# A change to a kernel

A Trainium2 kernel in raw Bass. Each change is traced through the code before it is run; then its result is given, and at the end why.

## The inputs

From the reference program:

~~~python
kernel_name = 'mk_xattn_ffn_d1_seqx_r4_17b2b6'
~~~

The reference program's inputs, by name, type and shape:

~~~text
x: float32 [1, 2048, 256]
ctx_1024: float32 [1, 1601, 256]
L0_xattn_w1: float32 [256, 1024]
L0_xattn_b1: float32 [1024]
L0_xattn_w2: float32 [1024, 256]
L0_xattn_b2: float32 [256]
L0_xattn_g1: float32 [256]
L0_xattn_beta1: float32 [256]
L0_xattn_g2: float32 [256]
L0_xattn_beta2: float32 [256]
L0_xattn_g3: float32 [256]
L0_xattn_beta3: float32 [256]
L0_ffn_wg: float32 [8, 256]
L0_ffn_w1: float32 [8, 512, 256]
L0_ffn_w3: float32 [8, 512, 256]
L0_ffn_w2: float32 [8, 256, 512]
~~~

## The kernel

This version passes the check below. Parts that the changes do not touch are left out, as marked.

~~~python
import numpy as np
import concourse.bass as bass
from concourse import mybir
from contextlib import ExitStack
F32, F16, U32, I32 = mybir.dt.float32, mybir.dt.float16, mybir.dt.uint32, mybir.dt.int32
ALU = mybir.AluOpType
ACT = mybir.ActivationFunctionType
X = mybir.AxisListType.X
P = 128
S, D = 2048, 256
L = 1601
DFF = 1024
NE, NI = 8, 512
TOP = 2
NT = S // P
KD = D // P
NZ = -(-L // P)
ZR = L - (NZ - 1) * P
KF = DFF // P
KI = NI // P
CH = 4 * P
TB = 4
NB = NT // TB
def full_tiles(blocks):
    return -(-(blocks * TB * TOP * P - NE * (P - 1)) // P)
PHASES = ((NB - 2, 0, full_tiles(NB - 2)),
          (NB - 1, full_tiles(NB - 2), full_tiles(NB - 1)),
          (NB, full_tiles(NB - 1), (TOP * S + NE * (P - 1)) // P))
EPS = 1e-5
WS = 64.0
SM = float(D) ** -0.5
MASKED = -60000.0
GS = 1024.0
SELF_SHIFT = -6.0
NP = KD * 2 + KI * D // CH
NJ = (TOP * S + NE * (P - 1)) // P
BL = NT
# ... lines 38 to 44 stand in the diff
def xattn_ffn_moe(nc, x, z, zT, w1, w2, wgT, we, b1, rows, out):
    with ExitStack() as ctx:
        def sb(name, shape, dt=F32):
            return ctx.enter_context(nc.sbuf_tensor(name, shape, dt))
        def sem(name):
            return ctx.enter_context(nc.semaphore(name))
        hrow = nc.dram_tensor("hrow", (S + SPARE * P, 2 * D), F16, kind="Internal").ap()
        ident = sb("ident", [P, P])
        ident16 = sb("ident16", [P, P], F16)
        mask = sb("mask", [P, P], F16)
        tri = sb("tri", [P, P], F16)
        ones = sb("ones", [P, P], F16)
        expo = sb("expo", [P, TB])
        bridge = sb("bridge", [P, 3])
        gap = sb("gap", [P, NJ])
        iota8 = sb("iota8", [P, NE])
        ebase = sb("ebase", [P, NE])
        cuts = sb("cuts", [P, NT])
        cutf = sb("cutf", [P, NT])
        tri8 = sb("tri8", [P, NE, NE])
        jot = sb("jot", [P, NJ])
# ... lines 66 to 72 left out
        arena = sb("arena", [P, NE * NP * 2 * CH], F16)
        ew = arena[:].rearrange("p (n a c) -> p n a c", a=2, c=CH)
        NA = NE * NP * 2 * CH
# ... lines 76 to 81 left out
        FREE0 = -(-NT * (DV + D) // (2 * CH))
        FREE1 = z0 // (2 * CH)
# ... lines 84 to 96 left out
        def row_cols(q, a, c):
            at, w = c * 2 * CH + a * (CH if c < 3 else P), CW[c]
            return prow[:, q, at:at + w]
        def prob_t(q, a, m, r):
            c, k = m // 4, m % 4
            at = q * 2 * NT * P + c * 2 * CH + a * (CH if c < 3 else P) + k * P
            return ph[:r, at:at + P]
        def ybT(u, a, k):
            if u == NB - 1 and a:
                return ph[:, 4096 + k * CH:4096 + (k + 1) * CH]
            return prow[:, k, ROW:ROW + CH] if a else ph[:, k * 2 * NT * P + ROW:k * 2 * NT * P + ROW + CH]
# ... lines 108 to 153 left out
        def q_row(t):
            return stage[:, t % 2, CH:PW].bitcast(F16)[:, :2 * D]
        def inside(buf, at, shape, dt=F32):
            n = int(np.prod(shape[1:]))
            v = buf[:].rearrange("p a b -> p (a b)")[:, at:at + n].bitcast(dt)
# ... lines 159 to 161 left out
        def route(j, at, shape, dt=F32):
            if j == 0:
                return inside(u, at, shape, dt)
            n = int(np.prod(shape[1:]))
            names = " ".join("abc"[:len(shape) - 1])
            return turned[:, at:at + n].bitcast(dt).rearrange(
# ... lines 168 to 178 left out
        def q_home(q, at, shape):
            v = stage[:, q, CH + at:CH + at + int(np.prod(shape[1:]))]
# ... lines 181 to 190 left out
        before = inside(qst, 7 * NJ, [P, NJ], U32)
# ... lines 192 to 206 left out
        def hot_rows(j):
            at = j * TB * TOP * P if j < NB - 1 else 5120
            return ph[:, at:at + TB * TOP * P].rearrange("p (k r) -> p k r", r=P)
# ... lines 210 to 218 left out
        ps = [ctx.enter_context(nc.psum_tensor(f"ps{n}", [P, CH], F32)) for n in range(8)]
        C_CH = -(-L // CH)
        CW = [CH] * (C_CH - 1) + [L - CH * (C_CH - 1)]
        psT = ps[4:6]
        psO = ps[6:8]
        psQ = ps[2:4]
        acc = ps[4:8]
        p16 = probT[:, 1].rearrange("p a t c -> p (a t c)").rearrange("p (s a c) -> p s a c", s=4, a=2)
        names = """vec_in b1_in x_pair x_in0 x_in1 x_in2 x_in3 consts fill_made z_in0 z_in1 z_in2 z_in3 stage_in0 stage_in1 st_hi st_lo
# ... lines 228 to 233 left out
            m_stat m_agg m_var m_rstd m_h m_hhi m_hlo h_t h_tr h_cp h_half r_logit r_lg r_rk r_used r_dl r_exp r_val r_cho r_rank r_run
            h_out x1_out fill_out r_count r_tab r_next r_made r_listed r_list chain links_p
            e_x0 e_x1 e_x2 e_x3 e_a0 e_a1 e_a2 e_a3 e_xtr e_xcp e_up e_sil e_act e_ahi e_alo e_down e_y
# ... lines 237 to 254 left out
        for k in range(KD):
            for a in range(0, DFF, CH):
                pieces.append((w1[k * P:(k + 1) * P, a:a + CH], wide(CH), w1s[:, 0, k, a:a + CH],
                               w1s[:, 1, k, a:a + CH], WS))
# ... lines 259 to 262 left out
        def expert_piece(n):
            return (we[n, :, :] if isinstance(n, int) else we[bass.ds(n, 1), :, :].rearrange("a p c -> p (a c)"),
                    wide(CH), ew[:, n, 0, :], ew[:, n, 1, :], WS)
# ... lines 266 to 273 left out
        def wait(eng, name, n):
            eng.wait_ge(sm[name], n)
# ... lines 276 to 299 left out
        def step_from(i):
            return sum(STEP_PIECES[:i]) + sum(len(CHUNK_PIECES[u]) for t, u in FIRST.items() if t < i)
# ... lines 302 to 306 left out
        def split_chunk(fn, eng, u, f):
            for n, at in enumerate(CHUNK_PIECES[u]):
                if at == f:
                    split_cross(fn, eng, chunk_from(u) + n)
        G_FF = N_SELF + len(cross)
        in_zT = -(-(z0 + 2 * NZ * D) // (2 * CH))
# ... lines 313 to 320 left out
        def rest_place(m):
            n = PLACE_OF[m % PLACES]
            if n < 4:
                return prob[:, 0, n * CH:(n + 1) * CH], f"z_in{n}", 16 * (N_SELF // SLOTS + m // PLACES + 1)
            if n < 6:
                q = (G_FF + n) % 2
                return stage[:, q, :CH], f"stage_in{q}", 16 * ((G_FF - N_SELF + 1 - q) // 2 + 1)
            return prob[:, 1, (n - 6) * CH:(n - 5) * CH], f"x_in{n - 6}", 32
# ... lines 329 to 366 left out
        NG = len(GROUPS)
        LAG = 2
        LAST_OF = [max(n for n, (j, _) in enumerate(GROUPS) if j == b) for b in range(NB)]
        def width_of(parts):
            return sum((TB - t0) * P for _, t0, _ in parts)
        L0_TRANS = {2: 1, 5: 2, 12: 3}
        L0_STATS = {2: 2, 9: 3}
        L0_NORM = {3: 2, 10: 3}
        L0_LOS = {2: 1, 5: 2, 12: 3}
        L0_VLO = {2: 1, 6: 2, 13: 3}
        S_ROWS = {LAST_OF[j] + LAG: j for j in range(NB - 1)}
        S_NORM = {LAST_OF[j] + LAG + 2: j for j in range(NB - 1)}
        FILL_AT = 8
        Q_AT = LAST_OF[2] + 3
        C_EARLY_AT = NG - 3
        SELF_PIECES = {7: 1}
        SELF_PIECES.update({s: 1 + s % 2 for s in range(14, 22)})
        SELF_PIECES.update({s: 2 - s % 2 for s in range(25, 33)})
        SELF_PIECES.update({s: 1 for s in range(33, NG)})
        assert sum(SELF_PIECES.values()) == N_SELF
# ... lines 387 to 394 stand in the diff
            return ps[2 - 2 * k] if u == NB - 1 else psT[k]
        def pv_sum(i):
            return ps[3][:, D:2 * D] if i == NT - 1 else psO[i % 2][:, :D]
        def q_cols(t):
# ... lines 399 to 420 stand in the diff
        def x_bank(n):
            if n < 2:
                return ps[2 - 2 * n][:, D:].bitcast(F16)
            return psT[n % 2][:, D:].bitcast(F16)
        block = ctx.enter_context(nc.Block())
        def store_x1(sp, j, tiles):
            wait(sp, "n_x1", j + 1)
            for n in tiles:
                sp.dma_start(out[n * P:(n + 1) * P, :], y[:, n, :]).then_inc(sm["x1_out"], 16)
        def h_turn(sp, j):
            wait(sp, "m_hlo", j + 1)
            for n in range(2):
                sp.dma_start_transpose(hT[:, 2 * n:2 * n + 2].rearrange("p m a k c -> p (m a k) c"),
                                       hs[:, 2 * n:2 * n + 2].rearrange("p m a d -> p (m a d)")
                                       ).then_inc(sm["h_t"], 16)
        def store_h(sp, j):
            wait(sp, "m_hlo", j + 1)
            sp.dma_start(hrow[j * TB * P:(j + 1) * TB * P, :].rearrange("(m p) c -> p m c", p=P),
                         hs.rearrange("p m a d -> p m (a d)")).then_inc(sm["h_out"], 16)
        @block.sync
        def _(sp):
# ... lines 442 to 486 left out
            for i in range(NT - 1):
# ... lines 488 to 508 left out
                for j, at in enumerate(FIRST_OUT):
                    if i in (at, at + 1):
                        store_x1(sp, j, range(j * TB + 2 * (i - at), j * TB + 2 * (i - at) + 2))
            def act_turn(n):
# ... lines 513 to 515 left out
                wait(sp, "e_alo", n + 1)
# ... lines 517 to 523 left out
            for n in range(NJ):
# ... lines 525 to 528 left out
                if n == H_AT:
# ... lines 530 to 533 left out
        def _(pool):
# ... lines 535 to 631 left out
            def rstd_of(pre, j):
                wait(pool, pre + "var", j + 1)
                g.tensor_tensor(rstd4[:], veps4[:], expo[:], ALU.pow).then_inc(sm[pre + "rstd"], 1)
            def out_scaled(j):
                rstd_of("n_", j)
# ... lines 637 to 671 left out
            def h_norm(j):
                rstd_of("m_", j)
# ... lines 674 to 706 left out
            rstd_of("n_", 2)
# ... lines 708 to 712 left out
            def gather(n):
# ... lines 714 to 718 left out
                wait(pool, "r_list", p + 1)
# ... lines 720 to 737 left out
                    pool.wait_ge(sm[f"e_add{(n - 1) % RING}"], done)
                    if n % RING != 1:
                        pool.wait_ge(sm[f"e_add{(n - 2) % RING}"], done)
                    g.tensor_tensor(gap[:, n:n + 1], expo[:, 0:1], expo[:, 0:1], ALU.mult)
                wait(pool, "e_y", n + 1)
                g.indirect_dma_start(out[:rows_of(p), :], bass.IndirectOffsetOnAxis(ridx[:, n:n + 1], 0),
                                     ys[:, n % RING, :], None, compute_op=ALU.add
                                     ).then_inc(sm[f"e_add{n % RING}"], 16)
            gather(0)
            gather(1)
            rstd_of("m_", 2)
            gather(2)
            gather(3)
            gather(4)
            rstd_of("n_", NB - 1)
            gather(5)
            gates(2)
            weigh(2)
            issued = 6
            for n in range(NJ):
                for _ in range(MOST):
# ... lines 759 to 768 stand in the diff
            add(NJ - 1)
        @block.scalar
        def _(act_):
            a = nc.scalar
            def copy(o, i):
                return a.activation(o, i, ACT.Copy)
            def l0_his(b):
                for k in range(KD):
                    wait(act_, "l0_tr", KD * b + k + 1)
                    copy(yT[:, 0, k, b * TB:(b + 1) * TB, :],
                         ps[2 + k][:].rearrange("p (m t) -> p m t", m=TB)).then_inc(sm["l0_hi"], 1)
                copy(yvh[:, b * TB:(b + 1) * TB, :D], y[:, b * TB:(b + 1) * TB, :]).then_inc(sm["l0_vhi"], 1)
            def c_exps(t, c):
                q, w = t % 2, CW[c]
                act_.wait_ge(sm["c_bias"], t + 1)
                a.activation(row_cols(q, 0, c), ps[c][:, :w], ACT.Exp, bias=nbias[:, q, :], scale=SM)
                a.activation(ps[c][:, :w], ps[c][:, :w], ACT.Exp, bias=nbias[:, q, :], scale=SM,
                             accum_out=esum[:, q, c:c + 1]).then_inc(sm["c_exp"], 1)
            def q_hi(t):
                if t > 2:
                    wait(act_, "s_y", t // TB + 1)
# ... lines 790 to 795 left out
            def s_exps(s):
                w = width_of(GROUPS[s][1])
                wait(act_, "s_scores", s + 1)
                a.activation(p16[:, s % 4, 0, :w], ps[s % 2][:, :w], ACT.Exp, bias=shift[:], scale=SM).then_inc(sm["s_exp"], 1)
                a.activation(ps[s % 2][:, :w], ps[s % 2][:, :w], ACT.Exp, bias=shift[:], scale=SM).then_inc(sm["s_exp"], 1)
# ... lines 801 to 842 left out
            def h_hi(j):
                wait(act_, "m_h", TB * (j + 1))
                if j:
                    wait(act_, "h_out", 16 * j)
                copy(hs[:, :, 0, :], h4).then_inc(sm["m_hhi"], 1)
            def h_copy(j, n):
                wait(act_, "h_tr", 2 * (j - 2) + n + 1)
                copy(hT[:, 2 * n:2 * n + 2].rearrange("p m a k c -> p (m a k c)"),
                     h_bank(j, n)[:].bitcast(F16)).then_inc(sm["h_cp"], 1)
# ... lines 852 to 857 left out
            def ffn(u):
                for f in range(KF):
# ... lines 860 to 864 left out
                    if u == 1 and f == 2:
                        h_hi(0)
                    if u == NB - 1 and f == 2:
                        out_scaled(2)
                    if u > 1:
                        for m in REST_AT[u].get(f, ()):
# ... lines 871 to 882 left out
            h_hi(1)
# ... lines 884 to 893 left out
            def silu(n, q):
                act_.wait_ge(sm["e_up"], n + 1)
                a.activation(sil[:, q, :], ps[2 * q][:], ACT.Silu, scale=1.0 / WS).then_inc(sm["e_sil"], 1)
            def act_hi(n, s):
# ... lines 898 to 900 left out
                copy(arow[:, s, 0, :], ps[2 * (s % 2) + 1][:]).then_inc(sm["e_ahi"], 1)
            def e_step(n, s, nxt=True):
                silu(n, s % 2)
                if nxt:
                    x_copy(n + 1, 1 - s % 2)
                act_hi(n, s)
            def weighted(n, s):
                act_.wait_ge(sm["e_down"], n + 1)
                wait(act_, "r_list", [p for p in range(3) if n >= PHASES[p][1]][-1] + 1)
                if n < RING:
                    wait(act_, "x1_out", 16 * TB * (NB - 2))
                else:
                    act_.wait_ge(sm[f"e_add{s}"], 4 * (n - s))
                a.activation(ys[:, s, :], psO[s % 2][:, :D], ACT.Copy, scale=rgate[:, n:n + 1]).then_inc(sm["e_y"], 1)
            x_copy(0, 0)
            x_copy(1, 1)
            h_hi(2)
            silu(0, 0)
            x_copy(2, 0)
            act_hi(0, 0)
            silu(1, 1)
            h_copy(2, 0)
            act_hi(1, 1)
            x_copy(3, 1)
            h_copy(2, 1)
            for n in range(2, E_LOOP):
# ... lines 927 to 939 stand in the diff
            copy(actT[:, (NJ - 1) % RING, 0].rearrange("p k c -> p (k c)"),
                 last_bank(0)).then_inc(sm["e_lcp"], 1)
        @block.tensor
        def _(pe):
            t = nc.tensor
            def mm3(o, lhs, rhs, first, last):
                for n, (a, b) in enumerate(PARTS):
                    r = t.matmul(o, lhs(a), rhs(b), start=first and n == 0, stop=last and n == 2)
                return r
            def l0_trans(b):
                if b:
                    wait(pe, "l0_lo", KD * b)
                for m in range(TB):
                    wait(pe, "l0_nrm", TB * b + m + 1)
                    for k in range(KD):
                        r = t.transpose(ps[2 + k][:, m * P:(m + 1) * P], y[:, b * TB + m, k * P:(k + 1) * P], ident[:])
                        if m == TB - 1:
                            r.then_inc(sm["l0_tr"], 1)
            def q_trans(t):
                wait(pe, "s_y", t // TB + 1)
# ... lines 960 to 966 left out
            def c_scores(t_, cs, first=False):
# ... lines 968 to 972 left out
                for c in cs:
# ... lines 974 to 986 left out
                    for k in range(KD):
                        r = mm3(ps[c][:, :w], lambda a: qT[:, q, a, k, :],
                                lambda b: zTs[:, b, k, c * CH:c * CH + w], k == 0, k == KD - 1)
# ... lines 990 to 993 left out
            def first_scores():
                for n, (k, a, b) in enumerate(((0, 0, 0), (1, 0, 0), (0, 0, 1), (0, 1, 0), (1, 0, 1), (1, 1, 0))):
# ... lines 996 to 999 left out
                    t.matmul(ps[0][:], yT[:, a, k, 0, :], yT[:, b, k, 0:TB, :], start=n == 0, stop=False)
                t.matmul(ps[0][:, :P], ident16[:], mask[:], start=False, stop=True).then_inc(sm["s_scores"], 1)
            def s_scores(s):
# ... lines 1003 to 1006 left out
                for n, (kt, t0, at) in enumerate(parts):
                    o = ps[s % 2][:, at:at + (TB - t0) * P]
# ... lines 1009 to 1012 left out
                    if diag:
                        r = t.matmul(ps[s % 2][:, at:at + P], ident16[:], mask[:], start=False, stop=True)
                r.then_inc(sm["s_scores"], 1)
            def s_pv(s):
                j, parts = GROUPS[s]
                wait(pe, "s_lo", s + 1)
                for kt, t0, at in parts:
                    wait(pe, "l0_vlo", kt // TB + 1)
                    for m in range(t0, TB):
# ... lines 1022 to 1025 left out
                        hi = p16[:, s % 4, 0, at + (m - t0) * P:at + (m - t0 + 1) * P]
                        lo = p16[:, s % 4, 1, at + (m - t0) * P:at + (m - t0 + 1) * P]
# ... lines 1028 to 1058 left out
            def c_pv(i):
# ... lines 1060 to 1064 left out
                else:
                    pe.wait_ge(sm["c_lo"], C_CH * NT)
                    wait(pe, "r_lg", 2)
# ... lines 1068 to 1107 left out
            def down(u, f):
# ... lines 1109 to 1116 left out
                for m in range(TB):
                    r = mm3(ps[4 + m][:, :D], lambda a: hidT[:, a, g % 4, m * P:(m + 1) * P],
# ... lines 1119 to 1123 left out
            def h_trans(j, half):
                wait(pe, "m_hlo", j + 1)
                if j < NB - 1:
                    pe.wait_ge(sm["c_lo"], C_CH * NT)
                for m in range(2):
                    for a in range(2):
                        for k in range(KD):
                            c = (m * 2 * KD + a * KD + k) * P
                            r = t.transpose(h_bank(j, half)[:].bitcast(F16)[:, c:c + P],
                                            hs[:, 2 * half + m, a, k * P:(k + 1) * P], ident16[:])
                r.then_inc(sm["h_tr"], 1)
            def logits(j):
                if j < 2:
                    wait(pe, "h_t", 32 * (j + 1))
                    pe.wait_ge(sm["c_lo"], C_CH * (AFTER_OF[j + 1] + 2))
                else:
                    wait(pe, "h_cp", min(2 * (j - 1), 3))
                if j == NB - 1:
                    wait(pe, "h_half", 1)
                for m in range(TB):
                    for k in range(KD):
                        r = mm3(lg_cols(j)[:, m * NE:(m + 1) * NE], lambda a: hT[:, m, a, k, :],
                                lambda b: wgs[:, b, k, :], k == 0, k == KD - 1)
                r.then_inc(sm["r_logit"], 1)
            def ranks(j):
                wait(pe, "consts", 25)
                wait(pe, "r_cho", j + 1)
                if j:
                    wait(pe, "r_run", j)
                for m in range(TB):
                    n = j * TB + m
                    o = rk_cols(j)[:, m * NE:(m + 1) * NE]
                    r = t.matmul(o, tri[:], cho[:, n, :], start=True, stop=n == 0)
                    for b in range(m):
                        r = t.matmul(o, ones[:], cho[:, j * TB + b, :], start=False, stop=j == 0 and b == m - 1)
                    if j:
                        r = t.matmul(o, ones[:], run[:, j - 1, :], start=False, stop=True)
                r.then_inc(sm["r_rank"], 1)
            def counts(p):
                wait(pe, "r_run", PHASES[p][0])
                t.matmul(count_cols(p), ones[:], run[:, PHASES[p][0] - 1, :], start=True,
                         stop=True).then_inc(sm["r_count"], 1)
            def make_lists(p):
                wait(pe, "r_made", p + 1)
                n = TB * TOP
                for k in range(pairs_of(p)):
                    r = t.matmul(list_cols(p), hot_rows(k // n)[:, k % n, :],
                                 spread(p)[:, k].rearrange("p a n -> p (a n)"),
                                 start=k == 0, stop=k == pairs_of(p) - 1)
                r.then_inc(sm["r_listed"], 1)
            for i in range(NT - 2):
# ... lines 1175 to 1192 left out
                if u:
                    logits(u - 1)
# ... lines 1195 to 1201 left out
                if u:
                    ranks(u - 1)
# ... lines 1204 to 1212 left out
            logits(1)
# ... lines 1214 to 1219 left out
            ranks(1)
            counts(0)
# ... lines 1222 to 1248 left out
            def e_ups(n, q):
                at = expert[n]
                pe.wait_ge(sm["e_xcp"], n + 1)
                if not (isinstance(n, int) and n < 2):
                    pe.wait_ge(sm["e_alo"], n - 1)
                for h in range(2):
                    for k in range(KD):
                        r = mm3(ps[2 * q + h][:], lambda a: xT[:, q, a * KD + k, :],
                                lambda b: ew[:, at + (k * 2 + h), b, :], k == 0, k == KD - 1)
# ... lines 1258 to 1260 left out
            def e_downs(n, s):
                q = s % 2
                at = expert.pop(n)
# ... lines 1264 to 1269 left out
                for k in range(KI):
                    r = mm3(psO[q][:, :D], lambda a: actT[:, s, a, k, :],
                            lambda b: ew[:, at + (2 * KD + k // 2), b, (k % 2) * D:(k % 2 + 1) * D],
# ... lines 1273 to 1277 left out
            up(3, 6)
            make_lists(0)
            down(3, 4)
            up(3, 7)
            down(3, 5)
            down(3, 6)
            wait(pe, "r_tab", 1)
            expert_of(0)
            down(3, 7)
            wait(pe, "f_lo", KF * NB - 2)
            x_trans(0, 0)
            wait(pe, "f_lo", KF * NB - 1)
            x_trans(1, 1)
            wait(pe, "f_lo", KF * NB)
            wait(pe, "st_lo", G_FF + len(rest))
            wait(pe, "e_xcp", 2)
            e_ups(0, 0)
            wait(pe, "n_u", NT)
            x_trans(2, 2)
            wait(pe, "r_list", 1)
            e_ups(1, 1)
# ... lines 1299 to 1318 stand in the diff
                    routing_read(2)
                if n == BEHIND:
                    wait(pe, "r_lg", NB - 1)
                if n >= BEHIND:
                    e_downs(n - BEHIND, (n - BEHIND) % RING)
# ... lines 1324 to 1345 stand in the diff
            e_downs(NJ - 3, (NJ - 3) % RING)
            def last_turn():
                for a, done in enumerate(("e_ahi", "e_alo")):
                    wait(pe, done, NJ)
                    for k in range(KI):
                        r = t.transpose(last_bank(a)[:, k * P:(k + 1) * P],
                                        arow[:, (NJ - 1) % RING, a, k * P:(k + 1) * P], ident16[:])
                    r.then_inc(sm["e_ltr"], 1)
            e_downs(NJ - 2, (NJ - 2) % RING)
            last_turn()
            e_downs(NJ - 1, (NJ - 1) % RING)
        @block.vector
        def _(dve):
            v = nc.vector
            links = [0]
            def link(ins):
                links[0] += 1
                ins.then_inc(sm["chain"], 1)
                dve.wait_ge(sm["chain"], links[0])
            def aggregate4(pre, b):
                for m in range(TB):
# ... lines 1367 to 1388 left out
            def l0_los(b):
                for k in range(KD):
                    wait(dve, "l0_hi", KD * b + k + 1)
                    v.tensor_tensor(yT[:, 1, k, b * TB:(b + 1) * TB, :],
                                    ps[2 + k][:].rearrange("p (m t) -> p m t", m=TB),
# ... lines 1394 to 1417 left out
            def maxes(pre, q, c, w, scores):
                dve.wait_ge(sm[pre + "scores"], scores)
                v.tensor_reduce(cmax[:, q, c:c + 1], ps[c][:, :w], X, ALU.max).then_inc(sm[pre + "cmax"], 1)
# ... lines 1421 to 1449 left out
            def between(ones_, others):
                for n in range(max(len(ones_), len(others))):
                    for part in (ones_, others):
                        if n < len(part):
                            part[n]()
# ... lines 1455 to 1466 left out
            def s_los(s):
                w = width_of(GROUPS[s][1])
                wait(dve, "s_exp", 2 * (s + 1))
                v.tensor_tensor(p16[:, s % 4, 1, :w], ps[s % 2][:, :w], p16[:, s % 4, 0, :w],
# ... lines 1471 to 1528 left out
            v.memset(prow[:, :, 2 * CH * 3:ROW].rearrange("p q (a c) -> p q a c", a=2)[:, :, :, ZR:], 0.0)
            def c_los(t, c):
                q, w = t % 2, CW[c]
                dve.wait_ge(sm["c_exp"], C_CH * t + c + 1)
                v.tensor_tensor(row_cols(q, 1, c), ps[c][:, :w], row_cols(q, 0, c),
# ... lines 1534 to 1557 left out
            def c_step(i):
# ... lines 1559 to 1569 left out
                between(early[1:], own)
# ... lines 1571 to 1598 left out
            def out_tile(j, m):
# ... lines 1600 to 1602 left out
                v.scalar_tensor_tensor(y[:, n, :], ps[4 + m][:, :D], 1.0 / WS, y[:, n, :],
# ... lines 1604 to 1619 left out
            def first_out(j):
                wait(dve, "n_rstd", j + 1)
                wait(dve, "n_cen", 2 * TB)
                wait(dve, "f_xb", j + 1)
                for m in range(TB):
                    r = v.scalar_tensor_tensor(blk(j, m), blk(j, m), rstd4[:, m:m + 1], xin[:, j % 2, m, :], ALU.mult,
                                               ALU.add)
                r.then_inc(sm["n_x1"], 1)
# ... lines 1628 to 1630 left out
            def x1_aggr(j):
                wait(dve, "m_stat", TB * (j + 1))
                aggregate4("m_", j)
            def h_norm(j):
                if j:
                    wait(dve, "r_logit", j)
                normalise4("m_", lambda m: y[:, j * TB + m, :], lambda m: h4[:, m, :], j, "m_h")
            def h_lo(j):
                wait(dve, "m_hhi", j + 1)
                v.tensor_tensor(hs[:, :, 1, :], h4, hs[:, :, 0, :], ALU.subtract).then_inc(sm["m_hlo"], 1)
            def choose_read(j):
                wait(dve, "r_logit", j + 1)
                if j:
                    dve.wait_ge(sm["c_scores"], C_CH * NT)
                else:
                    dve.wait_ge(sm["c_nrm"], AFTER_OF[1] + 1)
                v.tensor_scalar(logit(j).rearrange("p m e -> p (m e)"), lg_cols(j), 1.0 / WS, None,
                                ALU.mult).then_inc(sm["r_lg"], 1)
            def choose(j):
                wait(dve, "r_lg", j + 1)
                for m in range(TB):
                    r = v.max(top(j)[:, m, :], logit(j)[:, m, :])
                link(r)
                for m in range(TB):
                    r = v.max_index(topi(j)[:, m, :], top(j)[:, m, :], logit(j)[:, m, :])
                link(r)
                if j:
                    wait(dve, "r_exp", j)
                v.tensor_tensor(dl[:], top(j)[:, :, 1], top(j)[:, :, 0], ALU.subtract).then_inc(sm["r_dl"], 1)
                link(v.tensor_copy(topf[:], topi(j)[:, :, 0:TOP]))
                for c in range(TOP):
                    r = v.tensor_tensor(oh(j)[:, c], iota8[:].unsqueeze(1).broadcast_to([P, TB, NE]),
                                        topf[:, :, c].unsqueeze(2).broadcast_to([P, TB, NE]), ALU.is_equal)
                link(r)
                v.tensor_tensor(cho[:, j * TB:(j + 1) * TB, :], oh(j)[:, 0], oh(j)[:, 1], ALU.add).then_inc(sm["r_cho"], 1)
                wait(dve, "r_cho", j + 1)
                link(v.tensor_reduce(bsum, cho[:, j * TB:(j + 1) * TB, :].rearrange("p m e -> p e m"), X, ALU.add))
                if j:
                    v.tensor_tensor(run[:, j, :], run[:, j - 1, :], bsum, ALU.add).then_inc(sm["r_run"], 1)
                else:
# ... lines 1671 to 1677 stand in the diff
            def place(j):
                wait(dve, "r_rk", j + 1)
                b = slice(j * TB, (j + 1) * TB)
                link(v.tensor_tensor(oh(j), oh(j), slot(j).unsqueeze(1).broadcast_to([P, TOP, TB, NE]), ALU.mult))
                link(v.tensor_reduce(slotf.rearrange("p m c -> p c m"), oh(j), X, ALU.add))
                link(v.tensor_copy(sloti, slotf))
                link(v.tensor_scalar(rowi, sloti, P - 1, None, ALU.bitwise_and))
                v.tensor_copy(places[:, b, :], rowi)
                link(v.tensor_tensor(keys[:, b, :], sloti, rowi, ALU.subtract))
            def rows_hot(j):
                b = slice(j * TB, (j + 1) * TB)
                k = TB * TOP
                dve.wait_ge(sm["c_pv"], NT - 1 if j < 2 else NT)
                link(v.tensor_tensor(hot_rows(j), iotaP[:].unsqueeze(1).broadcast_to([P, k, P]),
                                     places[:, b, :].rearrange("p t c -> p (t c)").unsqueeze(2).broadcast_to([P, k, P]),
                                     ALU.is_equal))
            def tiles_hot(p):
                _, n0, n1 = PHASES[p]
                k, n = pairs_of(p), n1 - n0
                dve.wait_ge(sm["c_pv"], NT)
                link(v.scalar_tensor_tensor(hot_tiles(p), tkey[:, n0:n1].unsqueeze(1).broadcast_to([P, k, n]), float(P),
                                            keys.rearrange("p t c -> p (t c)")[:, :k].unsqueeze(2).broadcast_to([P, k, n]),
                                            ALU.mult, ALU.is_equal))
            def spread_vals(p, which=range(3)):
                _, n0, n1 = PHASES[p]
                k, n = pairs_of(p), n1 - n0
                wait(dve, "r_val", PHASES[p][0])
                for a in which:
                    r = v.tensor_tensor(spread(p)[:, :, a, :], hot_tiles(p),
                                        vals[:, a].rearrange("p t c -> p (t c)")[:, :k].unsqueeze(2).broadcast_to([P, k, n]),
                                        ALU.mult)
                if which[-1] == 2:
                    r.then_inc(sm["r_made"], 1)
            def list_read(p):
                _, n0, n1 = PHASES[p]
                wait(dve, "r_listed", p + 1)
                o = list_cols(p).rearrange("p (a n) -> p a n", a=3)
                v.tensor_scalar(rgate[:, n0:n1], o[:, 1, :], 1.0 / (GS * WS), None, ALU.mult)
                if p < 2:
                    link(v.tensor_scalar(ridx[:, n0:n1], o[:, 0, :], -1.0, None, ALU.add))
                else:
                    link(v.scalar_tensor_tensor(padded, o[:, 0, :], 0.0, padi[:, :n1 - n0], ALU.is_equal, ALU.mult))
                    link(v.scalar_tensor_tensor(ridx[:, n0:n1], o[:, 0, :], -1.0, padded, ALU.add, ALU.add))
                v.scalar_tensor_tensor(rgate[:, n0:n1], o[:, 2, :], 1.0 / (GS * WS), rgate[:, n0:n1], ALU.mult,
                                       ALU.add).then_inc(sm["r_list"], 1)
            def table_counts(p):
                wait(dve, "r_count", p + 1)
                if p == 0:
                    for q in range(2):
                        dve.wait_ge(sm[f"c_q{q}"], 16 * ((NT - 5 + q) // 2 + 1))
                cut = cuts if p == 2 else cutf
                v.tensor_tensor(used, count_cols(p).unsqueeze(2).broadcast_to([P, NE, NT]),
                                cut[:].unsqueeze(1).broadcast_to([P, NE, NT]), ALU.is_gt).then_inc(sm["r_used"], 1)
# ... lines 1731 to 1744 left out
            def table_keys(p):
                _, n0, n1 = PHASES[p]
                nj, n = n1 - n0, NE - 1
                pa, ju, at = past[:, :nj, :], jump[:, :nj, :], slice(n0, n1)
                if p:
                    link(v.scalar_tensor_tensor(skip[:, :n], rem[:, :n], -1.0, more[:, :n], ALU.mult, ALU.add))
                else:
                    link(v.tensor_scalar(skip[:], rem[:], -1.0, float(BL), ALU.mult, ALU.add))
                link(v.tensor_tensor(ju, pa, skip[:, :n].unsqueeze(1).broadcast_to([P, nj, n]), ALU.mult))
                link(v.tensor_reduce(tabf[:, 1, at], ju, X, ALU.add))
                if p:
                    link(v.scalar_tensor_tensor(tkey[:, at], tabf[:, 1, at], taken[:, 0:1], jot[:, :nj], ALU.add, ALU.add))
                else:
                    link(v.tensor_tensor(tkey[:, at], tabf[:, 1, at], jot[:, :nj], ALU.add))
            def table_experts(p):
                _, n0, n1 = PHASES[p]
                at = slice(n0, n1)
                link(v.tensor_reduce(tabf[:, 0, at], past[:, :n1 - n0, :], X, ALU.add))
                v.tensor_scalar(tab[:, 0, at], tabf[:, 0, at], float(NP), None, ALU.mult).then_inc(sm["r_tab"], 1)
# ... lines 1764 to 1783 left out
            def rest_los(un, f):
                for m in REST_AT[un].get(f, ()):
                    rest_lo(dve, m)
            for i in range(NT - 2):
# ... lines 1788 to 1806 left out
                if un:
                    h_lo(un - 1)
                split_chunk(split_lo, dve, un, 2)
                for f in range(3, KF):
                    hid_lo(un, f)
                    split_chunk(split_lo, dve, un, f)
                    if un and f == 5:
                        choose_read(un - 1)
# ... lines 1815 to 1817 left out
                if un:
                    place_read(un - 1)
# ... lines 1820 to 1826 left out
            h_lo(1)
# ... lines 1828 to 1842 left out
            choose_read(1)
# ... lines 1844 to 1850 left out
            place_read(1)
            table_counts(0)
# ... lines 1853 to 1862 left out
            table_keys(0)
# ... lines 1864 to 1870 left out
            table_experts(0)
# ... lines 1872 to 1876 left out
            tiles_hot(0)
            spread_vals(0)
# ... lines 1879 to 1883 left out
            list_read(0)
# ... lines 1885 to 1897 left out
            h_lo(2)
            def gated(n, q):
                dve.wait_ge(sm["e_sil"], n + 1)
                v.scalar_tensor_tensor(ps[2 * q + 1][:], ps[2 * q + 1][:], 1.0 / WS, sil[:, q, :], ALU.mult,
                                       ALU.mult).then_inc(sm["e_act"], 1)
            def act_lo(n, s):
                dve.wait_ge(sm["e_ahi"], n + 1)
                v.tensor_tensor(arow[:, s, 1, :], ps[2 * (s % 2) + 1][:], arow[:, s, 0, :],
                                ALU.subtract).then_inc(sm["e_alo"], 1)
            def weighted(n, s):
# ... lines 1908 to 1911 left out
                v.tensor_scalar(ys[:, s, :], psO[s % 2][:, :D], rgate[:, n:n + 1], None,
                                ALU.mult).then_inc(sm["e_y"], 1)
            def e_step(n, s, out=None):
                o = n - BEHIND if out is None else out
                gated(n, s % 2)
                weighted(o, o % RING)
                act_lo(n, s)
            j = NB - 1
            gated(0, 0)
            act_lo(0, 0)
            gated(1, 1)
            for m in range(TB):
                out_stats(j, m)
            act_lo(1, 1)
            out_moments(j)
            for n in range(2, E_LOOP):
                gated(n, n % 2)
                if n == 2:
                    choose_read(2)
                    choose(2)
                if n == 3:
                    place_read(2)
                    table_counts(1)
                if n == 4:
                    table_starts(1)
                if n == 5:
# ... lines 1938 to 1958 stand in the diff
                if n == 3:
                    place(2)
                if n == 4:
                    table_keys(1)
                if n == 5:
# ... lines 1964 to 1991 stand in the diff
                e_step(n, n % RING)
            weighted(NJ - 4, (NJ - 4) % RING)
            e_step(NJ - 1, (NJ - 1) % RING, NJ - 3)
            wait(dve, "e_ltr", 2)
            v.tensor_copy(actT[:, (NJ - 1) % RING, 1].rearrange("p k c -> p (k c)"),
                          last_bank(1)).then_inc(sm["e_lcp"], 1)
            weighted(NJ - 2, (NJ - 2) % RING)
            weighted(NJ - 1, (NJ - 1) % RING)
def kernel(**inputs):
    import concourse.bacc as bacc
    from concourse.bass_utils import run_bass_kernel_spmd
    a = {k: np.asarray(v) for k, v in inputs.items()}
    f = "L0_xattn_"
    ctx_ = a["ctx_1024"][0]
    w13 = np.stack([a["L0_ffn_w1"].transpose(0, 2, 1), a["L0_ffn_w3"].transpose(0, 2, 1)], axis=1)
    w13 = w13.reshape(NE, 2, KD, P, NI).transpose(0, 2, 1, 3, 4).reshape(NE, 2 * KD, P, CH)
    w2t = a["L0_ffn_w2"].transpose(0, 2, 1).reshape(NE, KI // 2, 2, P, D).transpose(0, 1, 3, 2, 4)
    arrays = {
        "x_in": a["x"][0],
        "z_in": ctx_,
# ... lines 2012 to 2015 left out
        "we_in": np.concatenate([w13, w2t.reshape(NE, KI // 2, P, CH)], axis=1).reshape(NE * NP, P, CH),
# ... lines 2017 to 2019 left out
    arrays = {k: np.ascontiguousarray(v) for k, v in arrays.items()}
    nc = bacc.Bacc("TRN2", target_bir_lowering=False, num_devices=1)
    args = [nc.dram_tensor(k, v.shape, mybir.dt.from_np(v.dtype), kind="ExternalInput").ap()
            for k, v in arrays.items()]
# ... lines 2024 to 2027 left out
~~~

## The check

Each version is built for the chip and then run in the instruction-level simulator with its race detector on. The run must end, and the outputs must be finite and agree with the reference within bounds. A version can fail by a data race, a semaphore race, a deadlock, NaN or inf, wrong values, a read of memory that it has not written, or a refusal by the build. The simulator fills memory that was never written with NaN and refuses most reads of bytes that still belong to an earlier tile. The race detector takes semaphore waits and drains, with what follows from them, as order. Queue order serves between TensorE's matmuls and transposes, except in the row-tile case below; on another engine it does not order a compute instruction's write after an earlier compute instruction's read, whatever the distance. It also counts as data races, when nothing orders them, two engines on one PSUM bank and 32-partition quadrant, reads included; two matmuls from different row tiles of one tiling mode into one bank and quadrant; and two Pool instructions in which different Q7 cores both read or both write the same 16 partitions, the cores being counted from each operand's start partition. A wait on an engine's compute instruction covers its earlier compute instructions. Most reads of SBUF or PSUM bytes last written under another tensor's name are refused, padding included.

## Change 1, to the kernel above

~~~diff
--- before.py
+++ after.py
@@ -38,7 +38,7 @@
 PW = 832
 PARTS = ((0, 0), (0, 1), (1, 0))
 RING, AHEAD, BEHIND = 4, 8, 3
-GATHERS_FROM = {1: 4, 2: 11}
+GATHERS_FROM = {1: 4, 2: 10}
 MOST = 2
 SPARE = 4
 WARM, WARM_ON = 10, 3
@@ -387,8 +387,8 @@
         def pieces_at(s):
             n = sum(SELF_PIECES[b] for b in SELF_PIECES if b < s)
             return range(n, n + SELF_PIECES.get(s, 0))
-        H_AT, LOGITS_AT, RANKS_AT = 10, 11, 12
-        LISTS_AT = {7: 1, RANKS_AT + 3: 2}
+        H_AT, LOGITS_AT, RANKS_AT = 9, 10, 11
+        LISTS_AT = {6: 1, RANKS_AT + 3: 2}
         E_LOOP = 17
         ACT_END = 14
         def psY(u, k):
@@ -399,22 +399,26 @@
             return psQ[t][:, P:P + D] if t < 2 else psT[0][:, :D]
         def psU(f):
             return ps[f % 3]
-        def spare(n):
-            return 2 - 2 * (n % 2)
+        def behind(n):
+            return psT[n % 2]
         def h_bank(j, half):
-            return psO[half] if j == 2 else ps[spare(H_AT) + half]
+            if j == 2:
+                return psO[half]
+            return ps[3 - 2 * ((H_AT + 1) % 2)] if half else behind(H_AT)
         def lg_cols(j):
             if j < 2:
                 return ps[3][:, P:P + TB * NE]
-            return (psO[0] if j == 2 else ps[spare(LOGITS_AT)])[:, :TB * NE]
+            return (psO[0] if j == 2 else behind(LOGITS_AT))[:, :TB * NE]
         def rk_cols(j):
             if j < 2:
                 return ps[3][:, P + TB * NE:P + 2 * TB * NE]
-            return (psO[1] if j == 2 else ps[spare(RANKS_AT) + 1])[:, :TB * NE]
+            return (psO[1] if j == 2 else behind(RANKS_AT))[:, :TB * NE]
         def count_cols(p):
-            return (ps[3], psO[1], ps[spare(RANKS_AT)])[p][:, CH - NE:]
+            if p == 2:
+                return behind(RANKS_AT)[:, TB * NE:(TB + 1) * NE]
+            return (ps[3], psO[1])[p][:, CH - NE:]
         def list_cols(p):
-            bank = ps[3] if p == 0 else ps[spare([n for n in LISTS_AT if LISTS_AT[n] == p][0])]
+            bank = ps[3] if p == 0 else behind([n for n in LISTS_AT if LISTS_AT[n] == p][0])
             return bank[:, :3 * (PHASES[p][2] - PHASES[p][1])]
         def last_bank(a):
             return ps[2 - 2 * ((NJ - 1) % 2) + a][:].bitcast(F16)[:, :CH]
@@ -759,10 +763,10 @@
                     if n and issued < min(NJ, n + AHEAD) and n >= GATHERS_FROM.get(phase_of(issued), 0):
                         gather(issued)
                         issued += 1
+                if n == 4:
+                    rstd_of("m_", NB - 1)
                 if n:
                     add(n - 1)
-                if n == 4:
-                    rstd_of("m_", NB - 1)
                 if n == LOGITS_AT - 3:
                     gates(NB - 1)
                     weigh(NB - 1)
@@ -927,13 +931,13 @@
                 silu(n, n % 2)
                 if n > 2:
                     x_copy(n + 1, 1 - n % 2)
-                if n == H_AT:
-                    h_copy(NB - 1, 0)
-                if n == H_AT - 1:
-                    h_hi(NB - 1)
                 act_hi(n, n % RING)
                 if BEHIND <= n < ACT_END:
                     weighted(n - BEHIND, (n - BEHIND) % RING)
+                if n == H_AT - 1:
+                    h_hi(NB - 1)
+                if n == H_AT:
+                    h_copy(NB - 1, 0)
             for n in range(E_LOOP, NJ):
                 e_step(n, n % RING, n + 1 < NJ)
             wait(act_, "e_ltr", 1)
@@ -1299,20 +1303,27 @@
             h_trans(2, 0)
             h_trans(2, 1)
             x_trans(3, 3)
-            def halves_read():
-                wait(pe, "h_cp", 3)
-                wait(pe, "h_half", 1)
             def routing_read(j):
                 wait(pe, "r_rk", j + 1)
                 wait(pe, "r_used", j - (NB - 3) + 1)
-            def e_step(n, s, nxt=True, between=None, banks=None):
+            def e_step(n, s, nxt=True):
                 q = s % 2
-                if banks:
-                    banks()
+                if n == H_AT + 2:
+                    wait(pe, "h_half", 1)
                 e_ups(n, q)
-                if between:
+                if n == 2:
+                    wait(pe, "e_alo", 2)
+                    logits(2)
+                if n == H_AT + 1:
                     wait(pe, "e_alo", n)
-                    between()
+                    h_trans(NB - 1, 1)
+                    wait(pe, "h_cp", 3)
+                if n == LOGITS_AT + 1:
+                    wait(pe, "r_lg", NB)
+                if n == RANKS_AT + 1:
+                    routing_read(NB - 1)
+                if n - 1 in LISTS_AT:
+                    wait(pe, "r_list", LISTS_AT[n - 1] + 1)
                 if nxt:
                     x_trans(n + 1, (s + 1) % RING)
                 if n == BEHIND + 1:
@@ -1324,22 +1335,19 @@
                 if n == BEHIND:
                     ranks(2)
                     counts(1)
+                if n == H_AT:
+                    h_trans(NB - 1, 0)
+                if n == LOGITS_AT:
+                    logits(NB - 1)
+                if n == RANKS_AT:
+                    ranks(NB - 1)
+                    counts(2)
+                if n in LISTS_AT:
+                    make_lists(LISTS_AT[n])
                 if n == NJ - 2:
                     e_downs(NJ - 4, (NJ - 4) % RING)
-            def h_pair(j):
-                h_trans(j, 0)
-                h_trans(j, 1)
-            def routed(j):
-                ranks(j)
-                counts(j - (NB - 3))
-            work = {2: lambda: logits(2), H_AT: lambda: h_pair(NB - 1), LOGITS_AT: lambda: logits(NB - 1), RANKS_AT: lambda: routed(NB - 1)}
-            read = {H_AT: lambda: halves_read(), LOGITS_AT: lambda: wait(pe, "r_lg", NB),
-                    RANKS_AT: lambda: routing_read(NB - 1)}
-            for at, p in LISTS_AT.items():
-                work[at] = lambda p=p: make_lists(p)
-                read[at] = lambda p=p: wait(pe, "r_list", p + 1)
             for n in range(2, E_LOOP):
-                e_step(n, n % RING, n > 2, work.get(n), read.get(n - 1))
+                e_step(n, n % RING, n > 2)
             for n in range(E_LOOP, NJ - 1):
                 e_step(n, n % RING)
             e_ups(NJ - 1, (NJ - 1) % 2)
@@ -1671,7 +1679,7 @@
                     v.tensor_copy(run[:, j, :], bsum).then_inc(sm["r_run"], 1)
             def place_read(j):
                 wait(dve, "r_rank", j + 1)
-                if 0 < j < NB - 1:
+                if j:
                     wait(dve, "r_count", j)
                 v.tensor_tensor(slot(j), rk_cols(j).rearrange("p (m e) -> p m e", m=TB),
                                 ebase[:].unsqueeze(1).broadcast_to([P, TB, NE]), ALU.add).then_inc(sm["r_rk"], 1)
@@ -1938,21 +1946,16 @@
                     rows_hot(2)
                 if n == 6:
                     centre(j, (0, 1))
-                if LISTS_AT.get(n) == 1:
-                    list_read(1)
-                if n == H_AT - 1:
-                    h_lo(j)
-                if n == H_AT:
+                if n == 7:
+                    first_out(j)
+                if n == H_AT + 1:
                     wait(dve, "h_tr", 4)
                     v.tensor_copy(hT[:, 2:4].rearrange("p m a k c -> p (m a k c)"),
                                   h_bank(j, 1)[:].bitcast(F16)).then_inc(sm["h_half"], 1)
-                if n == LOGITS_AT:
-                    choose_read(j)
-                if n == RANKS_AT:
-                    place_read(j)
-                    table_counts(2)
-                if LISTS_AT.get(n) == 2:
-                    list_read(2)
+                if n == 12:
+                    table_keys(2)
+                if n == 13:
+                    spread_vals(2, (1,))
                 if n >= ACT_END:
                     weighted(n - BEHIND, (n - BEHIND) % RING)
                 act_lo(n, n % RING)
@@ -1964,28 +1967,33 @@
                     tiles_hot(1)
                     spread_vals(1)
                 if n == 6:
+                    list_read(1)
+                    table_experts(1)
                     centre(j, (2, 3))
-                    table_experts(1)
                 if n == 7:
-                    first_out(j)
                     for m in range(TB):
                         x1_stats(j, m)
                     x1_aggr(j)
                 if n == 8:
                     h_norm(j)
                     table_rest(1)
+                    h_lo(j)
                 if n == LOGITS_AT:
+                    choose_read(j)
                     choose(j)
                 if n == RANKS_AT:
+                    place_read(j)
+                    table_counts(2)
                     place(j)
                     table_starts(2)
-                if n == RANKS_AT + 1:
-                    table_keys(2)
+                if n == 12:
+                    tiles_hot(2)
+                    spread_vals(2, (0,))
+                if n == 13:
                     rows_hot(j)
-                if n == RANKS_AT + 2:
-                    tiles_hot(2)
-                    spread_vals(2)
-                if n == RANKS_AT + 3:
+                    spread_vals(2, (2,))
+                if n == 14:
+                    list_read(2)
                     table_experts(2)
                     table_rest(2)
             for n in range(E_LOOP, NJ - 1):
~~~

### Trace

1. Hunks in order.
- `GATHERS_FROM` 2: 11→10, for Pool gathers of phase 2 tiles.
- `H_AT, LOGITS_AT, RANKS_AT` = 9, 10, 11; `LISTS_AT` = {6: 1, 14: 2}.
- Banks: `spare(n)` becomes `behind(n)` = psT[n%2] = ps[4+n%2]. h_bank(3,0)=ps[5], h_bank(3,1)=ps[3-2*0]=ps[3], lg_cols(3)=ps[4], rk_cols(3)=ps[5], count_cols(2)=ps[5] columns 32..39, list_cols(1)=ps[4], list_cols(2)=ps[4].
- Pool: `rstd_of("m_",3)` moves ahead of `add(3)` at n=4.
- Scalar: h_hi at n=8 and h_copy at n=9 move after `weighted`.
- PE: `halves_read`, `between` and `banks` go; most of the work is placed after e_downs, most of the waits after e_ups.
- Vector: `place_read` waits r_count for every j>0; list_read, h_lo, choose_read, place_read and table_counts move after act_lo; first_out moves before it; phase 2 work is split.

2. Loop on PE at step n: e_ups(n) into ps[2q], ps[2q+1] with q=n%2; waits; x_trans(n+1); routing_read(2) wait at n=4; e_downs(n-3); extra work. x_trans(n+1) uses `x_bank`: psT[(n+1)%2][:, D:], so ps[4+(n+1)%2] from fp32 column 256. It is also fp16: 256 fp32 columns, columns 256..511. So behind(n)=psT[n%2] is the bank of x(n), whose copy on ScalarE is x_copy(n), waited by e_ups(n) through `e_xcp >= n+1`. The work written at step n after e_ups(n) is therefore after x(n) was read. The next writer of that bank is x_trans(n+2) at step n+1, after the waits that follow e_ups(n+1).

3. H_AT=9. h_trans(3,0) at step 9 into ps[5], whole bank. Reader: ScalarE h_copy(3,0) at n=9. PE at step 10 waits for `e_alo >= 10`, runs h_trans(3,1), then waits `h_cp >= 3`, then x_trans(11) into psT[1]=ps[5]. The h_cp count: h_copy(2,0), h_copy(2,1), h_copy(3,0) give 3. Ordered.

4. h_trans(3,1) at step 10, into ps[3]. q=0 at n=10, so e_ups(10) wrote ps[0], ps[1]; ps[2], ps[3] belong to expert 9. ps[3]'s users are gated(9), act_hi(9), act_lo(9): e_alo ≥ 10 means act_lo(9) is done, which follows act_hi(9) and gated(9). Next writer of ps[3] is e_ups(11), before which `if n == H_AT + 2: wait(pe, "h_half", 1)` stands, with n=11. Vector reads ps[3] at n == H_AT+1 = 10, after waiting h_tr 4.

5. Is h_tr ≥ 4 and h_copy's own wait right? h_copy(3,0) waits 2*(1)+0+1=3; h_trans(2,*) give 2, h_trans(3,0) gives 3, and h_trans(3,1) gives 4. Right. logits(3) waits `h_cp, min(2*2,3)=3` and h_half 1.

6. Deadlock: vector at n=10 does gated(10), then waits h_tr 4. PE's h_trans(3,1) needs e_alo 10 = act_lo(9), which comes at vector n=9, earlier. m_hlo 4 comes from h_lo(3) at vector n=8 after act_lo(8). h_lo(3) needs m_hhi 4 from ScalarE h_hi(3) at n=8 after act_hi(8) and weighted(5). h_hi(3) waits `m_h, 16` from h_norm(3) at vector n=8, just ahead of h_lo, and `h_out, 48`. ScalarE's act_hi(8) needs e_act 9, from vector gated(8), earlier. weighted(5) needs e_down 6, from e_downs(5) at PE step 8, which needs actT(5), transposed by the sync queue. No cycle there.

7. Vector h_norm(3) waits r_logit 3 (logits(2) at PE step 2) and presumably m_rstd 4. Pool's rstd_of("m_",3) at n=4 waits m_var 4, set by x1_aggr(3) at vector n=7, after act_lo(7). Now Pool waits here before add(3). Does vector n=7 need add(3)? ScalarE weighted(n≥4) waits `e_add{s}, 4*(n-s)`: weighted(4) waits e_add0 16, i.e. add(0). weighted(7) needs add(3), at ScalarE n=10. Pool's m_rstd needs vector through n=7, which needs ScalarE silu(7), x_copy(8), act_hi(7), and weighted up to 3 or 4. weighted(4) at ScalarE n=7 needs add(0), already issued at Pool n=1. Pool's gathers matter too: `issued < n+AHEAD` at n=4 runs before rstd, and reaches up to tile 11 less the gating, so x_trans(8) and x_trans(9) have rows. add(3) comes after m_var, so weighted(7) at ScalarE n=10 is later. No cycle.

8. Pool gathers at n≤4 are gated by r_list phases: GATHERS_FROM[1]=4. `phase_of(issued)` for phase 1 begins at PHASES[1][1]: full_tiles(2) = ceil((2048-1016)/128)=ceil(8.06)=9. full_tiles(3)=ceil((3072-1016)/128)=ceil(16.06)=17. NJ=(4096+1016)//128=39. So tiles 9..16 are phase 1. At Pool n=4 with MOST=2, gather(9) would wait `r_list 2`, produced by vector list_read(1). That now runs at vector n=6 after act_lo(6), against n=7 before act_lo(7) earlier. Which gathers are issued? Initially issued=6; n=0 is barred by `if n`. n=1: limit 9, issues 6, 7; n=2: limit 10, issues 8, then tile 9 is held since 2<4; n=3 held; n=4: gather 9, 10, waiting on r_list 2.

9. Does r_list 2 depend on Pool's later work? list_read(1) waits r_listed 2: make_lists(1) at PE step 6 after e_downs(3); needs r_made 2 from spread_vals(1) at vector n=5; r_val 3 from weigh(2), before the loop. PE step 6: e_downs(3) needs actT(3), x_trans(7) needs gather(7), issued at n=1. Vector n=6 needs ScalarE n=6: weighted(3) has `n < RING`, so it waits x1_out. list_read(1) comes at vector n=6, after centre(3,(0,1)), before n=7's first_out, which needs n_rstd 4 (issued on Pool before the loop). Fine.

10. Pool add(3) later than r_list 2 and m_var 4: add(3) needs e_y 4. Pool add(4) at n=5, weighted(8) at step 11. Pool n=LOGITS_AT-3=7: gates(3) waits for r_dl/choose(3) at vector n=10; Pool then has done add(6), so weighted(10) waiting add(6) is met, weighted(11) at ScalarE n=14 needs add(7). choose(3) at vector 10 needs ScalarE up to 10, weighted(7) needing add(3). Satisfied. x_trans(11..12) needs gathers by Pool n=7: limit 15, two a step: n=4: 9,10; 5: 11,12; 6: 13 (limit 14); 7: 14. Rows enough through vector n=10.

11. r_rk, r_used counts: routing_read(3) waits r_rk 4 and r_used 3-1+1=3, at PE step 12 before x_trans(13) into ps[5]. rk_cols(3)=ps[5] columns 0..31, counts 32..39. ranks(3) and counts(2) at step 11 after e_downs(8).

12. Bank sharing of two accumulation groups: ranks: several groups with start=True, in sequence, disjoint columns, each finished before the next; count after. A start clears bits only, so finished groups keep data. Vector place_read(3) waits r_rank 4 and now `r_count, 3`: counts(2) is the last PE write in ps[5], so no collision between read and count matmul. counts(2) waits `r_run 4`; that is choose(3)'s increment, at vector n=10. Vector place_read is at n=11. r_count count: counts(0), (1), (2)=3. For j=1: waits r_count 1, j=2: r_count 2, as before.

13. logits(3) at step 10 into ps[4]: x(10) had been copied (e_xcp 11). Order within step 10: h_trans(3,1), wait h_cp 3, x_trans(11) to ps[5], e_downs(7) into psO[1], logits(3). logits waits h_half 1: vector n=10 before act_lo(10). PE needs nothing later. Vector's n=10 copy needs PE step 10's h_trans only. Then choose_read(3) after act_lo(10): r_logit 4. The ScalarE act_hi(10) needs e_act 11 by gated(10): earlier. At step 11, `r_lg 4` precedes x_trans(12) into ps[4].

14. Does the PE wait r_lg 4 at step 11 deadlock with vector n=10? Vector n=10's weighted is ScalarE's until ACT_END=14. choose_read waits only PE step 10. Closed.

15. logits(2): `if n == 2: wait e_alo 2; logits(2)` into psO[0] with nxt False, the same sequence as before. hT reuse: h_copy(3,0) overwrites hT[0:2] after logits(2); h_norm(3) waits r_logit 3, and h_copy waits h_tr 3 on PE, later than logits(2) on its queue. `hs` rewriting: h_hi(3) follows h_out 48; h_trans(2) read hs; covered by h_norm's r_logit 3, through m_h.

16. hT halves: vector copies hT[2:4] while logits(2) read them; h_tr 4 follows logits(2) on PE. Ordered.

17. LISTS_AT: make_lists(1) at 6 into ps[4], columns 0..3*8=24; PE waits r_list 2 at step 7 before x_trans(8) into ps[4]. make_lists(2) at step 14 into ps[4]; 3*22=66 columns; r_list 3 at step 15 before x_trans(16) into ps[4]. list_read(2) at vector n=14 after act_lo(14), needing r_made 3 from `spread_vals(2,(2,))` at n=13.

18. list_read(2) vs r_made: `which[-1] == 2` for (2,) true; (0,) and (1,) not. Default range(3) still true. r_val 4 is demanded by spread_vals(2,(0,)) at vector n=12: PHASES[2][0]=4; weigh(3) at Pool n=7 after gates. Pool gates(3) comes after add(6), which needs weighted(6) at ScalarE n=9. Fine.

19. Vector phase 2 order: n=11 place(3), table_starts(2); n=12 table_keys(2) before act_lo(12); then tiles_hot(2), spread 0; n=13 spread 1, then act_lo, rows_hot(3), spread 2. r_made is on the last spread; DVE's semaphore wait covers earlier instructions, so rows_hot is covered too.

20. Buffer question: tiles_hot(2) now runs before rows_hot(3), and both lie in reused memory. hot_rows(3) is ph[5120:6144]. Does hot_tiles(2) or spread(2) overlap? Their definitions (lines 210–218) are left out; rows_hot(3) preceded tiles_hot(2) earlier, and both were live together for make_lists(2), so they must be disjoint: hot_rows were read by PE with spread(2), and hot_tiles only by spreading. If hot_tiles(2) overlapped hot_rows(3), the earlier order would have destroyed rows before the lists. Spread and tiles likewise coexist.

21. spread(2) overwrite while make_lists(1) reads spread(1): r_listed 2 was waited at vector n=6. hot_tiles(2) the same. ybT for u=3, a=1 uses ph[4096:5120], clear of 5120.

22. table_keys(2) uses rem and past from table_starts(2); table_experts(2) at n=14 uses past, kept. Does spread(2) overlap past/jump? Previously table_keys at 12, spread at 13, table_experts at 14: same relative order.

23. list_read(2) before table_experts(2): earlier also before. list_read(1) before table_experts(1): earlier table_experts(1) at 6 preceded list_read at 7. Table data r_tab 2: PE/e expert_of waits for r_tab, no bank effect; table_experts(1) now follows the wait for r_listed 2 at PE step 6. Does PE need r_tab 2 before make_lists(1)? Tile 9's expert is first used in e_ups(9), or fetched a step or more early; the expert_of call for it is left out. The first nine tiles are phase 0, so step 6 is unlikely to want tile 9.

24. Tile 17's r_tab 3 from vector n=14, after list_read(2), waits make_lists(2) at PE step 14. PE step 14 handles x_trans(15). Tile 17 is beyond. Pool's gather(17) for r_list 3 at Pool n≥10: issued by then limited to 17; Pool at n=10 has done add(9). gather(17) blocks until vector n=14; weighted(11) at ScalarE n=13? n-3=11 at n=14, ACT_END excludes it: vector weighted(11) at n=14 before act_lo(14). It needs e_add3 for tile 7: add(7), at Pool n=8. weighted(10) at ScalarE 13 needs add(6). Vector's list_read(2) at n=14 needs weighted(11) only. But does gather(17) get issued at n=10? add(9) happens at n=10 after the gather, so only add(8) is done; weighted(12) at n=15 needs add(8). Met. And r_list 3 comes at n=14, before it. x_trans(15), (16) need gathers 15, 16: n=8: 15, n=9: 16. Good.

25. first_out(3) moved before act_lo(7): needs n_rstd 4, n_cen 8 and f_xb 4. centre(3,(2,3)) runs at n=6 and increments n_cen for ... first_out waits 2*TB=8, unchanged. n_rstd from Pool pre-loop. list_read's DVE read of gate columns: ridx 9..16 are new columns. The y reads have waits in left-out lines; x1_stats(3) now follows act_lo(7) and formerly followed first_out directly, so whatever wait stands there still stands after.

26. ScalarE h_hi(3) after act_hi(8): writes hs, reads h4 from Vector. The h4 memory is the same. h_lo(3) directly after h_norm and table_rest(1), waiting m_hhi 4. PE h_trans(3,0) at step 9 waits m_hlo 4.

27. ps[5] banks vs. ScalarE h_copy(3,0) at n=9 after weighted(6) and x_copy(10). x_copy(10) is ps[4]. PE step 9: x_trans(10) ps[4], e_downs(6), h_trans(3,0). ScalarE act_hi(9) precedes; no PE dependence beyond. x_copy(11) at ScalarE 10 needs x_trans(11), after h_cp 3: h_copy earlier on ScalarE. Closed.

28. The remaining unseen matter: x_trans waits that guard psT from e.g. out-tile reads; `x_trans(2,2)` waits n_u earlier. h_trans fp16 transposes start: each overwrites, and logits groups use start, so zero regions do not harm. Forecast: every moved access keeps an order. The riskiest is h_trans(3,1) in ps[3] between expert 9 and e_ups(11), closed by `wait(pe, "e_alo", n)` and `wait(pe, "h_half", 1)`. A pass is expected, with hidden buffer aliases (hot_tiles, padded) as the residual risk.

Verdict before the run: it passes the check (chance of passing: 76 in 100).

### Result

The version passed the check.

## Why change 1 passed

A near version failed with a data race:

~~~text
PsumBankConflict: PSUM bank conflict (core 0): DVE READ(ps5) and the earlier PE WRITE(ps5) both use PSUM bank 5, partitions 0-31, and nothing orders them: the earlier instruction is PE instruction #2858 and engine DVE is only synchronized with PE instructions through #2857.
Prior Instruction I-7444 :  PE Matmult wait:S[r_run]>=4 out=[dt.float32@ps5_set+32:[[512, 128], [1, 8]]] in=[dt.float16@qst_set+968:[[1024, 128], [1, 8]], dt.float16@ones_set:[[128, 128], [1, 128]]] start_tensor_calc=True stop_tensor_calc=True tile_size=(128, 128) tile_position=(0, 0)  update:S[r_count]++1
[cut]
~~~

From that version to this one:

~~~diff
--- before.py
+++ after.py
@@ -1680,5 +1680,5 @@
             def place_read(j):
                 wait(dve, "r_rank", j + 1)
-                if 0 < j < NB - 1:
+                if j:
                     wait(dve, "r_count", j)
                 v.tensor_tensor(slot(j), rk_cols(j).rearrange("p (m e) -> p m e", m=TB),
~~~

The tightest place is bank ps[5] at n = 11. The change puts `rk_cols(3)` in `behind(RANKS_AT)`, which is psT[1] = ps[5], columns 0 to 31, and `count_cols(2)` in the same bank, columns 32 to 39. PE runs `ranks(NB - 1)` and then `counts(2)`, whose matmul writes that bank after the increment of r_rank. VectorE's `place_read(3)` reads columns 0 to 31.

With the old guard `if 0 < j < NB - 1`, j = 3 waited only for r_rank 4, so the read could meet the count matmul. The near version's message names exactly this: the PE matmul at `ps5_set+32`, waiting `S[r_run]>=4` and updating `S[r_count]++1`, is #2858, while DVE is synchronized only through #2857. The columns differ; the bank and partitions do not. The PSUM page of the Trainium skill says that two engines on one bank and quadrant collide even at disjoint columns.

`if j:` makes j = 3 wait for r_count 3, which `counts(2)` itself raises. In the kernel before, the counts lay in `ps[spare(RANKS_AT)]` and the ranks in `ps[spare(RANKS_AT) + 1]`, two banks, so j = 3 needed no such wait.

On a chip. No chip run of this version is shown, and a pass in the simulator leaves that open.

The trace in hindsight. The forecast was right. Step 12 decided it: it puts ranks and counts in ps[5] and has `place_read` wait for r_count 3 before reading. Step 28 calls h_trans(3,1) in ps[3] the riskiest access; the near version broke at the ps[5] pair of step 12. Step 10 is false in "weighted(11) at ScalarE n=14": `ACT_END` is 14, so VectorE does it, as step 24 says. Step 22 is false in "Previously table_keys at 12, spread at 13, table_experts at 14": with `RANKS_AT` at 12 they stood at 13, 14 and 15, though the relative order it draws from them is right. Step 24's "Pool at n=10 has done add(9)" is false and is corrected later in the same step. Step 23's "step 6 is unlikely to want tile 9" is a guess on left-out lines; step 20 infers disjoint buffers from the old order, and step 28 leaves hidden aliases open. The pass settles those doubts for the simulator only.

To carry over. When a change packs two matmul results into one PSUM bank and quadrant, check that the reader of the first waits for the matmul that writes the second, or that this matmul waits for the reader, even if their columns are disjoint.
